# Rescheduling of the output-projection stage's head: finer-grained loads spread over the last attention group, and reordered Pool, Scalar and Vector work around the first two tiles

A Trainium2 kernel in raw Bass, reviewed for correctness before it was run.

## The reference

~~~python
import numpy as np
import jax
import jax.numpy as jnp
def _softmax(x, axis=-1):
    return jax.nn.softmax(x, axis=axis)
def _gelu(x):
    return jax.nn.gelu(x, approximate=True)
def _silu(x):
    return jax.nn.silu(x)
def _sigmoid(x):
    return jax.nn.sigmoid(x)
def _layernorm(x, axis=-1, eps=1e-05):
    m = jnp.mean(x, axis=axis, keepdims=True)
    v = jnp.var(x, axis=axis, keepdims=True)
    return (x - m) / jnp.sqrt(v + eps)
def _scatter_add(tgt, idx, src, axis=0):
    return tgt.at[idx].add(src)
def _segment_sum(src, seg, n):
    return jax.ops.segment_sum(src, seg, n)
kernel_name = 'mk_cond_seq_d1_seqx_r2_8a3083'
def setup_inputs(seed: int=0):
    np.random.seed(seed)
    _w = jnp.asarray
    def _rec_inputs():
        import jax
        import jax.numpy as jnp
        _rk = jax.random.key(seed)
        x = -0.0002928 + 1 * jax.random.normal(jax.random.fold_in(_rk, 1), (2, 2048, 512), jnp.float32)
        _lenS = 2048 - jax.random.randint(jax.random.fold_in(_rk, 7), (2,), 0, max(1, 2048 // 4) + 1, jnp.int32)
        _lenS2 = 2048 - jax.random.randint(jax.random.fold_in(_rk, 8), (2,), 0, max(1, 2048 // 4) + 1, jnp.int32)
        cond_1024 = 0.000887014 + 1.03683 * jax.random.normal(jax.random.fold_in(_rk, 11), (2, 512), jnp.float32)
        return (x, cond_1024)
    x, cond_1024 = _rec_inputs()
    def _L0_cond_setup():
        import jax, jax.numpy as jnp
        import numpy as np
        EPS = float(np.finfo(np.float32).eps)
        def _rmsnorm(x, g):
            return x * jax.lax.rsqrt(jnp.mean(x * x, axis=-1, keepdims=True) + EPS) * g
        def _silu(x):
            return x * jax.nn.sigmoid(x)
        def _swiglu(x):
            a, gate = jnp.split(x, 2, axis=-1)
            return a * _silu(gate)
        def _rope(x):
            T, hd = (x.shape[1], x.shape[-1])
            inv_freq = 1.0 / 10000.0 ** (jnp.arange(0, hd, 2, dtype=jnp.float32) / hd)
            ang = jnp.arange(T, dtype=jnp.float32)[:, None] * inv_freq[None, :]
            cos = jnp.cos(ang)[None, :, None, :]
            sin = jnp.sin(ang)[None, :, None, :]
            x0, x1 = (x[..., 0::2], x[..., 1::2])
            o0 = x0 * cos - x1 * sin
            o1 = x1 * cos + x0 * sin
            return jnp.stack([o0, o1], axis=-1).reshape(x.shape)
        def _mha(x, w_qkv, b_qkv, w_ao, b_ao, n_head):
            B, T, C = x.shape
            hd = C // n_head
            qkv = x @ w_qkv + b_qkv
            q, k, v = jnp.split(qkv, 3, axis=-1)
            q = _rope(q.reshape(B, T, n_head, hd)).transpose(0, 2, 1, 3)
            k = _rope(k.reshape(B, T, n_head, hd)).transpose(0, 2, 1, 3)
            v = v.reshape(B, T, n_head, hd).transpose(0, 2, 1, 3)
            attn = jnp.einsum('bhqd,bhkd->bhqk', q, k) * (1.0 / np.sqrt(hd))
            attn = jax.nn.softmax(attn, axis=-1)
            out = jnp.einsum('bhqk,bhkd->bhqd', attn, v)
            out = out.transpose(0, 2, 1, 3).reshape(B, T, C)
            return out @ w_ao + b_ao
        def _ffn(x, w_fc, b_fc, w_fo, b_fo):
            return _swiglu(x @ w_fc + b_fc) @ w_fo + b_fo
        key = jax.random.key(seed)
        ks = jax.random.split(key, 10)
        B, T, D, H = (2, 1024, 512, 16)
        s = 0.02
        return {'x': jax.random.normal(ks[0], (B, T, D), jnp.float32), 'time_emb': jax.random.normal(ks[1], (B, D), jnp.float32), 'g1': jnp.ones((D,), jnp.float32), 'g2': jnp.ones((D,), jnp.float32), 'w_qkv': jax.random.normal(ks[2], (D, 3 * D), jnp.float32) * s, 'b_qkv': jnp.zeros((3 * D,), jnp.float32), 'w_ao': jax.random.normal(ks[3], (D, D), jnp.float32) * s, 'b_ao': jnp.zeros((D,), jnp.float32), 'w_fc': jax.random.normal(ks[4], (D, 8 * D), jnp.float32) * s, 'b_fc': jnp.zeros((8 * D,), jnp.float32), 'w_fo': jax.random.normal(ks[5], (4 * D, D), jnp.float32) * s, 'b_fo': jnp.zeros((D,), jnp.float32), 'w_t1': jax.random.normal(ks[6], (D, 2 * D), jnp.float32) * s, 'b_t1': jnp.zeros((2 * D,), jnp.float32), 'w_t2': jax.random.normal(ks[7], (D, 4 * D), jnp.float32) * s, 'b_t2': jnp.zeros((4 * D,), jnp.float32)}
    _L0_cond_all = _L0_cond_setup()
    _L0_cond_in = {k: v for k, v in _L0_cond_all.items() if k in ('g1', 'g2', 'w_qkv', 'b_qkv', 'w_ao', 'b_ao', 'w_fc', 'b_fc', 'w_fo', 'b_fo', 'w_t1', 'b_t1', 'w_t2', 'b_t2')}
    del _L0_cond_all
    return {'x': x, 'cond_1024': cond_1024, 'L0_cond_g1': _L0_cond_in['g1'], 'L0_cond_g2': _L0_cond_in['g2'], 'L0_cond_w_qkv': _L0_cond_in['w_qkv'], 'L0_cond_b_qkv': _L0_cond_in['b_qkv'], 'L0_cond_w_ao': _L0_cond_in['w_ao'], 'L0_cond_b_ao': _L0_cond_in['b_ao'], 'L0_cond_w_fc': _L0_cond_in['w_fc'], 'L0_cond_b_fc': _L0_cond_in['b_fc'], 'L0_cond_w_fo': _L0_cond_in['w_fo'], 'L0_cond_b_fo': _L0_cond_in['b_fo'], 'L0_cond_w_t1': _L0_cond_in['w_t1'], 'L0_cond_b_t1': _L0_cond_in['b_t1'], 'L0_cond_w_t2': _L0_cond_in['w_t2'], 'L0_cond_b_t2': _L0_cond_in['b_t2']}
def reference(x, cond_1024, L0_cond_g1, L0_cond_g2, L0_cond_w_qkv, L0_cond_b_qkv, L0_cond_w_ao, L0_cond_b_ao, L0_cond_w_fc, L0_cond_b_fc, L0_cond_w_fo, L0_cond_b_fo, L0_cond_w_t1, L0_cond_b_t1, L0_cond_w_t2, L0_cond_b_t2):
    import jax
    import jax.numpy as jnp
    def _L0_cond_ref(x, time_emb, g1, g2, w_qkv, b_qkv, w_ao, b_ao, w_fc, b_fc, w_fo, b_fo, w_t1, b_t1, w_t2, b_t2):
        import jax, jax.numpy as jnp
        import numpy as np
        EPS = float(np.finfo(np.float32).eps)
        def _rmsnorm(x, g):
            return x * jax.lax.rsqrt(jnp.mean(x * x, axis=-1, keepdims=True) + EPS) * g
        def _silu(x):
            return x * jax.nn.sigmoid(x)
        def _swiglu(x):
            a, gate = jnp.split(x, 2, axis=-1)
            return a * _silu(gate)
        def _rope(x):
            T, hd = (x.shape[1], x.shape[-1])
            inv_freq = 1.0 / 10000.0 ** (jnp.arange(0, hd, 2, dtype=jnp.float32) / hd)
            ang = jnp.arange(T, dtype=jnp.float32)[:, None] * inv_freq[None, :]
            cos = jnp.cos(ang)[None, :, None, :]
            sin = jnp.sin(ang)[None, :, None, :]
            x0, x1 = (x[..., 0::2], x[..., 1::2])
            o0 = x0 * cos - x1 * sin
            o1 = x1 * cos + x0 * sin
            return jnp.stack([o0, o1], axis=-1).reshape(x.shape)
        def _mha(x, w_qkv, b_qkv, w_ao, b_ao, n_head):
            B, T, C = x.shape
            hd = C // n_head
            qkv = x @ w_qkv + b_qkv
            q, k, v = jnp.split(qkv, 3, axis=-1)
            q = _rope(q.reshape(B, T, n_head, hd)).transpose(0, 2, 1, 3)
            k = _rope(k.reshape(B, T, n_head, hd)).transpose(0, 2, 1, 3)
            v = v.reshape(B, T, n_head, hd).transpose(0, 2, 1, 3)
            attn = jnp.einsum('bhqd,bhkd->bhqk', q, k) * (1.0 / np.sqrt(hd))
            attn = jax.nn.softmax(attn, axis=-1)
            out = jnp.einsum('bhqk,bhkd->bhqd', attn, v)
            out = out.transpose(0, 2, 1, 3).reshape(B, T, C)
            return out @ w_ao + b_ao
        def _ffn(x, w_fc, b_fc, w_fo, b_fo):
            return _swiglu(x @ w_fc + b_fc) @ w_fo + b_fo
        n_head = 16
        tp = _swiglu(time_emb @ w_t1 + b_t1) @ w_t2 + b_t2
        shift1, scale1, shift2, scale2 = jnp.split(tp, 4, axis=-1)
        h = _rmsnorm(x, g1) * (1.0 + scale1[:, None, :]) + shift1[:, None, :]
        x = x + _mha(h, w_qkv, b_qkv, w_ao, b_ao, n_head)
        h = _rmsnorm(x, g2) * (1.0 + scale2[:, None, :]) + shift2[:, None, :]
        x = x + _ffn(h, w_fc, b_fc, w_fo, b_fo)
        return x
    x = _L0_cond_ref(x, cond_1024, L0_cond_g1, L0_cond_g2, L0_cond_w_qkv, L0_cond_b_qkv, L0_cond_w_ao, L0_cond_b_ao, L0_cond_w_fc, L0_cond_b_fc, L0_cond_w_fo, L0_cond_b_fo, L0_cond_w_t1, L0_cond_b_t1, L0_cond_w_t2, L0_cond_b_t2)
    return x
_drawn_inputs = setup_inputs
def setup_inputs(seed=0):
    import zlib
    import numpy as np
    out = dict(_drawn_inputs(seed))
    spreads = {'L0_cond_g1': (1.0, 0.6),
     'L0_cond_g2': (1.0, 0.559),
     'L0_cond_b_qkv': (0.0, 0.1),
     'L0_cond_b_ao': (0.0, 0.8),
     'L0_cond_b_fc': (0.0, 0.8),
     'L0_cond_b_fo': (0.0, 0.8),
     'L0_cond_b_t1': (0.0, 0.8),
     'L0_cond_b_t2': (0.0, 0.284)}
    factors = {'cond_1024': 3.461, 'L0_cond_w_t1': 3.496, 'L0_cond_w_t2': 3.227}
    for name, (base, spread) in spreads.items():
        noise = np.random.default_rng([zlib.crc32(name.encode()), seed]).standard_normal(out[name].shape)
        drawn = base * np.exp(spread * noise) if base else spread * noise
        out[name] = jnp.asarray(drawn.astype(out[name].dtype))
    for name, factor in factors.items():
        out[name] = (out[name] * factor).astype(out[name].dtype)
    return out
~~~

## The kernel before

This version passed the check below.

Parts that the change does not touch are left out, as marked.

~~~python
from contextlib import ExitStack
import concourse.bass as bass
from concourse import mybir
F32 = mybir.dt.float32
F32R = mybir.dt.float32r
ALU = mybir.AluOpType
ACT = mybir.ActivationFunctionType
AX = mybir.AxisListType
NB, T, D, H = 2, 2048, 512, 16
HD = D // H
F = 4 * D
P = 128
KT = D // P
TB = 512
SUB = TB // P
NJ = T // TB
GH = P // HD
NG = NB * H // GH
NK = T // P
UNITS = NG * NJ
EPS = 1.1920928955078125e-07
SCALE = 1.0 / HD ** 0.5
C_BT1, C_BT2, C_G1, C_G2, C_BQK, C_COND, C_BFC = 0, 8, 24, 28, 32, 40, 48
C_BV = C_BFC + 2 * F // P
C_ALL = C_BV + KT
# ... lines 26 to 28 left out
KB = 1024
BASE = 16512
class Memory:
# ... lines 32 to 37 left out
    def banks(self, *names):
        with ExitStack() as stack:
            return [stack.enter_context(self.nc.psum_tensor(f"{self.stage}_{name}", [P, n, 512], F32)) for name, n in names]
    def sem(self, name):
        return self.stack.enter_context(self.nc.semaphore(f"{self.stage}_{name}"))
def rms_newton(dve, ms, r, y, e, sqrt_done, n, own, base, rstd_ready):
# ... lines 44 to 49 left out
    dve.wait_ge(own, base + 3)
    dve.tensor_scalar(e[:], e[:], -0.5, 1.5, ALU.mult, ALU.add).then_inc(own, 1)
    dve.wait_ge(own, base + 4)
    dve.tensor_tensor(y[:], y[:], e[:], ALU.mult).then_inc(rstd_ready, 1)
def stage_a(nc, whole, io, keep, scratch, first):
# ... lines 55 to 97 left out
    NT = 2 * KT
    NP = NT // 2
    TILES = NB * NJ
    FIRST_AT = NJ
# ... lines 102 to 111 left out
    ORDER = ring()
    PLACE = {what: at for at, what in enumerate(ORDER)}
# ... lines 114 to 138 left out
    def sync(sp):
        for name, at, n in (("b_t1", C_BT1, 8), ("b_t2", C_BT2, 16), ("g1", C_G1, 4), ("g2", C_G2, 4), ("b_fc", C_BFC, 32)):
            sp.dma_start(rows[at:at + n, :], io[name].rearrange("(m p) -> m p", p=P)).then_inc(rows_in, 16)
        sp.dma_start(rows[C_BQK:C_BQK + 8, :], io["b_qkv"][0:2 * D].rearrange("(m p) -> m p", p=P)).then_inc(rows_in, 16)
        sp.dma_start(rows[C_BV:C_BV + KT, :], io["b_v"].rearrange("(m p) -> m p", p=P)).then_inc(rows_in, 16)
        sp.dma_start(rows[C_COND:C_COND + 8, :], io["cond"].rearrange("b (k p) -> (b k) p", p=P)).then_inc(rows_in, 16)
        for k in range(KT):
            sp.dma_start(wt1[:, k, :], io["w_t1"][k * P:(k + 1) * P, :]).then_inc(wt1_in[k], 16)
# ... lines 147 to 158 left out
        def store(name, src, ready, credit, done, blk, p):
            pair = NP * blk + p
            at = blk % NJ * TB
            for half in range(2):
                sp.wait_ge(ready, 2 * pair + half + 1 + credit)
                sp.dma_start(qk_out[name][p // 2, blk // NJ, p % 2, half, :, :, at:at + TB],
                             f32(src[:, p % 2, half, :])).then_inc(done[p % 2], 16)
        def load_x(blk):
            sp.wait_ge(xn_done, SUB * blk)
            sp.dma_start(x[:], xv[blk // NJ, blk % NJ]).then_inc(x_in, 16)
        load_x(1)
        load_tables(sp, 1)
        for blk in range(TILES):
# ... lines 172 to 188 left out
            if blk == 1:
                for name, src, done in (("ao_hi", ao_hi, aohi_done), ("ao_lo", ao_lo, aolo_done)):
                    sp.wait_ge(done, KT)
                    sp.dma_start(scratch[name].rearrange("p (k n) -> p k n", k=KT), f32(src[:])).then_inc(keep["ao_stored"], 16)
            if blk == 2:
                sp.wait_ge(keep["ao_stored"], 32)
# ... lines 195 to 200 left out
    def scalar(act):
        act.sem_inc(hhi_done, 2)
        act.dma_start(x[:], xv[0, 0]).then_inc(x_in, 16)
        def squares(n):
            act.wait_ge(x_in, 16 * (n + 1))
            if n:
                act.wait_ge(xT_done, KT * n)
# ... lines 208 to 242 left out
        for part in (slice(0, 2 * D), slice(2 * D, 3 * D)):
            for k in range(KT):
                if part.start == 0:
                    act.wait_ge(w_in[k], 16)
                    if k == 2:
                        read_back(0)
                act.activation(w_hi[:, k, part], wraw[:, k, part], ACT.Copy).then_inc(whi_done, 1)
        for c in range(KT):
            round_h(0, c)
        for blk in range(TILES):
# ... lines 253 to 263 left out
            if blk == 1:
                act.wait_ge(ao_in, 16)
                for k in range(KT):
                    act.activation(ao_hi[:, k, :], ao_f[:, k, :], ACT.Copy).then_inc(aohi_done, 1)
            for i in range(SUB):
                if blk + 1 < TILES and i % 2 == 0:
# ... lines 270 to 272 left out
    def gpsimd(pool):
# ... lines 274 to 282 left out
        for n in range(1, 2 * KT):
            k, part = n % KT, slice(2 * D, 3 * D) if n >= KT else slice(0, 2 * D)
            pool.wait_ge(whi_done, n + 1)
            if n == KT:
                pool.wait_ge(h_ready, KT + 2)
            pool.tensor_tensor(w_lo[:, k, part], wraw[:, k, part], f32(w_hi[:, k, part]), ALU.subtract).then_inc(wlo_ready, 1)
        def rotate(blk, p):
            pair = NP * blk + p
# ... lines 291 to 301 left out
        for blk in range(TILES):
# ... lines 303 to 311 left out
            if blk == 1:
                for k in range(KT):
                    pool.wait_ge(aohi_done, k + 1)
                    pool.tensor_tensor(ao_lo[:, k, :], ao_f[:, k, :], f32(ao_hi[:, k, :]), ALU.subtract).then_inc(aolo_done, 1)
                pool.wait_ge(aolo_done, KT)
    def vector(dve):
# ... lines 318 to 343 left out
        def means(n):
            dve.wait_ge(ss_done, n + 1)
            dve.tensor_scalar(ms[:], ss[:], 1.0 / D, EPS, ALU.mult, ALU.add).then_inc(ms_ready, 1)
        def rstd(n):
            rms_newton(dve, ms, root, y, e, sqrt_done, n + 1, own, 4 * n, rstd_ready)
        def modulate(n, lo=0, hi=KT + 1):
            s, b = n % 2, n // NJ
            for c in range(lo, hi):
                item = KT * n + c
                if c < KT:
# ... lines 354 to 356 left out
                    dve.tensor_scalar(hf[:, c % 2, :], bank(("t", n, c)), cond_ab[:, b, A1, c:c + 1],
                                      cond_ab[:, b, B1, c:c + 1], ALU.mult, ALU.add).then_inc(hf_ready, 1)
                if c:
                    dve.wait_ge(hhi_done, item + 2)
# ... lines 361 to 366 left out
        dve.tensor_copy(condz[:, :, 0:NB], cond).then_inc(cond_ready, 1)
        dve.tensor_reduce(pick[:], ident[:].rearrange("p (k r) -> p r k", r=HD)[:, 0:NB, :], AX.X, ALU.add).then_inc(cond_ready, 1)
        means(0)
        rstd(0)
# ... lines 371 to 375 left out
        dve.tensor_tensor(hb[:], ps_c[:, 1, 0:2 * KT * NB].rearrange("p (n b) -> p n b", b=NB),
                          chan[:, C_BT1:C_BT1 + 8].unsqueeze(2).broadcast_to([P, 8, NB]), ALU.add).then_inc(hb_ready, 1)
        dve.wait_ge(gate_ready, 1)
        dve.tensor_tensor(ztz[:, :, 0:NB], hb[:, 0:KT, :], gate[:], ALU.mult).then_inc(zt_ready, 1)
# ... lines 380 to 386 left out
        for blk in range(TILES):
            more = blk + 1 < TILES
            at = first["at"](blk - FIRST_AT)
            for t in range(NT):
# ... lines 391 to 394 left out
                for table, to in (((0, 0), (1, 3)), ((1, 1), (0, 2)))[half]:
                    dve.scalar_tensor_tensor(prod[:, p % 2, to, :], ps_qk[:, (NT * blk + t) % 3, :], chan[:, C_BQK + t:C_BQK + t + 1],
                                             tab[:, blk % 2, table, :], ALU.add, ALU.mult).then_inc(prod_ready, 1)
                if blk >= FIRST_AT:
                    first["vector"](dve, at[t], at[t + 1])
# ... lines 400 to 414 left out
    def tensor(pe):
# ... lines 416 to 441 left out
        pe.wait_ge(rows_in, 8 * 16)
        pe.transpose(ps_c[:, 0, 0:C_ALL], rows[:], ident[0:C_ALL, 0:C_ALL]).then_inc(rowsT, 1)
        pe.wait_ge(cond_ready, 2)
        for k in range(KT):
# ... lines 446 to 454 left out
        for blk in range(TILES):
# ... lines 456 to 458 left out
            for t in range(NT):
# ... lines 460 to 462 left out
                for k in range(KT):
                    if t == 0:
                        pe.wait_ge(h_ready, KT * blk + k + 1 + 2)
                        if blk == 0:
                            pe.wait_ge(whi_done, k + 1)
                            pe.wait_ge(wlo_ready if k else wlo_first, max(k, 1))
                    for w, h in ((w_hi, h_hi), (w_hi, h_lo), (w_lo, h_hi)):
                        last = pe.matmul(ps_qk[:, (NT * blk + t) % 3, :], w[:, k, t * P:(t + 1) * P], h[s][:, k, :],
# ... lines 471 to 498 left out
PAIRS = NK // 2 - 1
ADDS = PAIRS + 1
RING = 8
LEAD = 3
EARLY = 4
TURN_AT = 3
SUMS_AT = 4 * 8 + LEAD
# ... lines 506 to 509 left out
def stage_b(nc, whole, io, keep, scratch):
    m = Memory(nc, whole, "b")
    ident, ones = keep["ident"], keep["ones"]
    KR, QR = 3 * HD, 3 * HD + 2
# ... lines 514 to 534 left out
    ITEMS = GH * SUB * 4
    STEPS = GH * NK
    ORDER, TURN = ("smsmsmms", "msmsmsms"), 10
    PER = ITEMS // NK
    AHEAD = PER * (NK - TURN)
    D_AT = 7
    assert SUMS_AT == GH * (D_AT + 1) + LEAD and ITEMS == STEPS
    PLACES = ITEMS + AHEAD + 1
    TURNED = ITEMS + TURN_AT
# ... lines 544 to 554 left out
    def load_values(sp, G, i, half):
        part = slice(NK // 2 * half, NK // 2 * (half + 1))
        sp.dma_start(vg[i][:, part, :], scratch["v"][G][:, part, :]).then_inc(v_in[i], 16)
    def load_queries(sp, u):
        G, c, i = u // NJ, u % NJ, u % 4
        for r, src in enumerate((qk_hi, qk_hi, qk_lo)):
            sp.dma_start(f32(qs[i][r * HD:(r + 1) * HD, :, :]), src[0, G, :, :, c * TB:(c + 1) * TB]).then_inc(q_in[i], 16)
    def load_maxima(sp, n):
        i, qslot = n % 2, n % 4
        for row, (src, ready, credit) in enumerate(((m_hi, mhi_ready, 0), (m_lo, mlo_ready, 1))):
            sp.wait_ge(ready, n + 1 + credit)
            sp.dma_start(scratch["m"][i, row].rearrange("(r p) -> r p", p=P), f32(src[:])).then_inc(m_out, 16)
        sp.wait_ge(m_out, 32 * (n + 1))
        sp.dma_start(f32(qs[qslot][KR:QR, :, :]).rearrange("r h n -> r (h n)"), scratch["m"][i]).then_inc(m_in[i], 16)
    def first_loads(sp, tile):
        if tile >= 2:
# ... lines 571 to 636 left out
    def store_output(sp, n):
        sp.wait_ge(o_read, n + 1)
        G, c = (n - 1) // NJ, (n - 1) % NJ
        sp.dma_start(scratch["o"][G, :, c * TB:(c + 1) * TB], o_sb[:]).then_inc(o_stored, 16)
    def spread_denominators(sp, n):
        sp.wait_ge(d_read, n + 2)
        sp.dma_start(scratch["d"], d_sb[0:P:HD, :]).then_inc(d_out, 16)
        sp.wait_ge(d_out, 16 * (n + 2))
        if n > 1:
            sp.wait_ge(r_out, 16 * GH * (n - 1))
        sp.dma_start(dcol[:], scratch["d"].rearrange("h (r c) -> (h r) c", r=HD)).then_inc(dcol_in, 16)
    def store_reciprocals(sp, n):
        sp.wait_ge(recip, n)
        G, c = (n - 1) // NJ, (n - 1) % NJ
        dst = scratch["r"][G, :, c * TB:(c + 1) * TB].rearrange("h (r c) -> h r c", r=HD)
        for h in range(GH):
            sp.dma_start(dst[h], dcol[h * HD:(h + 1) * HD, :]).then_inc(r_out, 16)
    def outputs_stored(sp, n, reciprocals):
        sp.wait_ge(o_stored, 16 * (n + 2))
# ... lines 656 to 730 left out
    def add_pair(pool, u, n):
        pair_landed(pool, u, n)
        pool.wait_ge(pool_added, added(u, n) - 1)
        pool.tensor_tensor(acc[u % 2][:], acc[u % 2][:], pt[:, (2 * n + 3) % RING, :, :], ALU.add).then_inc(pool_added, 1)
    def gpsimd_late(pool, k):
        if k:
            pool.sem_inc(pool_added, 1)
        add_pair(pool, UNITS - 1, PAIRS - 2 + k)
    def gpsimd(pool, stage_a):
# ... lines 740 to 743 left out
        def first_pair(u):
            pool.wait_ge(p_ready, STEPS * (u + 1) + GH * 2)
            pool.wait_ge(d_ps, u + 1)
            pool.tensor_tensor(acc[u % 2][:], pt[:, 0, :, :], pt[:, 1, :, :], ALU.add).then_inc(pool_added, 1 if u else 2)
        def fold_pair(u, n):
            kt, g = 2 * n + 3, PAIRS * u + n
            pool.wait_ge(pv_done, NK * u + RING - 1 + kt + 1)
            pool.dma_start(pt[:, kt % RING, :, :], pt[:, (kt - 1) % RING, :, :], accum_op=ALU.add).then_inc(pair_in[g % 2], 16)
        for u in range(UNITS):
            first_pair(u)
# ... lines 754 to 876 left out
    def tensor_tail(pe):
        denominators(pe, UNITS)
    return {"first": first, "sync": sync, "sync_tail": sync_tail, "scalar": scalar, "scalar_tail": scalar_tail, "gpsimd": gpsimd, "gpsimd_late": gpsimd_late,
            "vector_early": vector_early, "vector": vector, "vector_tail": vector_tail, "tensor": tensor, "tensor_tail": tensor_tail,
            "store_output": store_output, "buffers_free": buffers_free, "outputs_stored": outputs_stored, "slot_free": slot_free, "st_done": st_done,
            "pv_done": pv_done, "p_ready": p_ready, "max_done": max_done, "mlo_ready": mlo_ready, "d_ps": d_ps, "d_read": d_read,
            "o_read": o_read, "STEPS": STEPS, "ITEMS": ITEMS}
def stage_e(nc, whole, io, keep, scratch, out, b):
    m = Memory(nc, whole, "e")
    NF = F // P // 2
    TILES = NB * NJ
    ident, chan, cond_ab = keep["ident"], keep["chan"], keep["cond_ab"]
    oa_f, oa = m.both("oa", [P, KT, TB], 0)
    ob_f, ob = m.both("ob", [P, KT, TB], 8 * KB)
    wo_hi = m.sb("wo_hi", [P, KT, D], 16 * KB, F32R)
    y = [m.sb(f"y{s}", [P, SUB, D], at * KB) for s, at in enumerate((24, 66))]
    raw1 = m.sb("raw1", [P, 2, 2, KT, P], 32 * KB)
    raw2 = m.sb("raw2", [P, 2, D], 40 * KB)
    bao, bfo = m.sb("bao", [P, D], 44 * KB), m.sb("bfo", [P, D], 46 * KB)
    wo_lo = m.sb("wo_lo", [P, KT, D], 50 * KB, F32R)
    h_hi = [m.sb(f"h_hi{s}", [P, KT, TB], at * KB, F32R) for s, at in enumerate((58, 194))]
    h_f, h_lo = zip(*(m.both(f"h_lo{s}", [P, KT, TB], at * KB) for s, at in enumerate((178, 186))))
# ... lines 899 to 905 left out
    ps_a, ps_g, ps_p, ps_y, ps_t = m.banks(("a", 1), ("g", 1), ("p", 1), ("y", SUB), ("t", 1))
    names = ("wo_in", "bias_in", "o_in", "on_ready", "ohi_ready", "olo_ready", "xb_ready", "ps_done",
             "x2_ready", "ss_done", "ms_ready", "sqrt_done", "own", "rstd_ready", "xn_done", "xT_done", "hf_ready",
             "hhi_done", "h_ready", "bf_ready", "w1hi_done", "w1_ready", "whi_done", "w_ready", "g_ps", "a_ps", "sg_ready", "uf_ready",
             "uhi_ready", "ulo_ready", "fo_done", "y_done")
    (wo_in, bias_in, o_in, on_ready, ohi_ready, olo_ready, xb_ready, ps_done, x2_ready, ss_done,
     ms_ready, sqrt_done, own, rstd_ready, xn_done, xT_done, hf_ready, hhi_done, h_ready, bf_ready, w1hi_done, w1_ready, whi_done,
     w_ready, g_ps, a_ps, sg_ready, uf_ready, uhi_ready, ulo_ready, fo_done, y_done) = (m.sem(n) for n in names)
    w_in, y_in, h_in, h_stored, y_stored = ([m.sem(f"{n}{s}") for s in range(2)] for n in
                                            ("w_in", "y_in", "h_in", "h_stored", "y_stored"))
    x_in = [[m.sem(f"x_in{s}{half}") for half in range(2)] for s in range(2)]
    STEPS, ITEMS = b["STEPS"], b["ITEMS"]
    w_fc = io["w_fc"].rearrange("(k p) (t f n) -> t f p k n", p=P, t=2, n=P)
    o_src = scratch["o"].rearrange("(b g) p n -> b p g n", b=NB)
    r_src = scratch["r"].rearrange("(b g) h n -> b h g n", b=NB)
    h_dram = {n: scratch[n].rearrange("(b c) p n -> b p c n", b=NB) for n in ("h_hi", "h_lo")}
    xv, yv, ov = (a.rearrange("b (j s p) c -> b j p s c", j=NJ, s=SUB) for a in (io["x"], scratch["y1"], out))
    GATE, VALUE = 1, 0
    P_AT, T_AT = 2, 5
    LAST = UNITS - 1
    HOME = NJ * (NG - 1)
    SECOND = [TILES - 1, TILES - 2] + [c + s for c in range(0, TILES - 2, 2) for s in (1, 0)]
    def rows(c):
        return slice(c % NJ * TB, (c % NJ + 1) * TB)
    def load_products(sp, c):
        sp.dma_start(oa_f[:], o_src[c // NJ, :, :, rows(c)]).then_inc(o_in, 16)
    def load_reciprocals(sp, c):
        for h in range(GH):
            sp.dma_start(ob_f[h * HD:(h + 1) * HD, :, :],
                         r_src[c // NJ, h:h + 1, :, rows(c)].broadcast_to([HD, KT, TB])).then_inc(o_in, 16)
    def load_outputs(sp, c):
        load_products(sp, c)
        load_reciprocals(sp, c)
    def load_x(sp, c):
        for half in range(2):
            part = slice(SUB // 2 * half, SUB // 2 * (half + 1))
            sp.dma_start(y[c % 2][:, part, :], xv[c // NJ, c % NJ][:, part, :]).then_inc(x_in[c % 2][half], 16)
    def load_first(sp, n):
        for t in range(2):
            sp.dma_start(raw1[:, n % 2, t], w_fc[t, n]).then_inc(w_in[n % 2], 16)
    def load_second(sp, n):
        sp.dma_start(raw2[:, n % 2, :], io["w_fo"][n * P:(n + 1) * P, :]).then_inc(w_in[n % 2], 16)
    def head_sync(sp, u, step):
        at = 3 * (u - HOME) + step
        if at == 0:
            b["outputs_stored"](sp, u, u - 1)
            load_products(sp, 0)
        if at == 1:
            load_reciprocals(sp, 0)
        if at in (3, 4):
            name, dst = (("ao_hi", wo_hi), ("ao_lo", wo_lo))[at - 3]
            sp.wait_ge(keep["ao_stored"], 32)
            sp.dma_start(f32(dst[:]), scratch[name].rearrange("p (k n) -> p k n", k=KT)).then_inc(wo_in, 16)
        if at == 5:
            load_x(sp, 0)
        if at in (6, 7):
            load_first(sp, at - 6)
        if at == 8:
            for name, dst in (("b_ao", bao), ("b_fo", bfo)):
                sp.dma_start(dst[:], io[name].rearrange("(o n) -> o n", o=1).broadcast_to([P, D])).then_inc(bias_in, 16)
            for n in range(2):
                load_second(sp, n)
        if at == 11:
            sp.wait_ge(ps_done, SUB)
            load_reciprocals(sp, 1)
    def sync(sp):
        for s in range(2):
            sp.sem_inc(y_stored[s], 64)
        def load_weights(n):
            sp.wait_ge(w_ready, n - 1)
            load_first(sp, n)
            load_second(sp, n)
        def store_y(dst, q, c):
            for i in range(SUB):
                sp.wait_ge(y_done, SUB * (q + 1) + i + 1)
                sp.dma_start(dst[c // NJ, c % NJ][:, i, :], y[c % 2][:, i, :]).then_inc(y_stored[c % 2], 16)
        b["store_output"](sp, UNITS)
        for n in range(2, NF):
            load_weights(n)
            if n == 2:
                sp.wait_ge(xT_done, KT)
                load_products(sp, 1)
            if n == 3:
                sp.wait_ge(b["st_done"], STEPS * (UNITS + 1))
                load_x(sp, 1)
        b["sync_tail"](sp)
        for q in range(TILES):
            if 0 < q < TILES - 1:
                store_y(yv, q - 1, q - 1)
                sp.wait_ge(y_stored[(q - 1) % 2], 64 * ((q - 1) // 2 + 2))
                load_x(sp, q + 1)
            if q < TILES - 2:
                sp.wait_ge(h_ready, KT * (q + 1))
                for name, src in (("h_hi", h_hi), ("h_lo", h_lo)):
                    sp.dma_start(h_dram[name][q // NJ, :, :, rows(q)], f32(src[q % 2][:])).then_inc(h_stored[q % 2], 16)
                sp.wait_ge(xT_done, KT * (q + 2))
                if q == NJ - 2:
                    b["outputs_stored"](sp, UNITS, UNITS)
                load_outputs(sp, q + 2)
        for n in range(NF, 2 * NF):
            load_weights(n)
        for r, c in enumerate(SECOND):
            q, s = TILES + r, c % 2
            if r + 2 < TILES:
                to = SECOND[r + 2]
                sp.wait_ge(a_ps, NF * (q + 1))
                for name, buf in (("h_hi", h_hi), ("h_lo", h_lo)):
                    sp.dma_start(f32(buf[s][:]), h_dram[name][to // NJ, :, :, rows(to)]).then_inc(h_in[s], 16)
            store_y(ov, q, c)
            if r + 2 < TILES:
                sp.wait_ge(y_stored[s], 64 * (NJ + r // 2 + 1))
                sp.dma_start(y[s][:], yv[to // NJ, to % NJ]).then_inc(y_in[s], 16)
        for s in range(2):
            sp.wait_ge(y_stored[s], 64 * 2 * NJ)
    def gpsimd(pool):
        def take_in(c):
            pool.wait_ge(o_in, 16 * (GH + 1) * (c + 1))
            for k in range(KT):
                pool.tensor_tensor(oa_f[:, k, :], oa_f[:, k, :], ob_f[:, k, :], ALU.mult).then_inc(on_ready, 1)
        def add_first(c):
            for i in range(SUB):
                if i % 2 == 0:
                    pool.wait_ge(x_in[c % 2][i // 2], 16 * (c // 2 + 1))
                pool.tensor_tensor(y[c % 2][:, i, :], y[c % 2][:, i, :], bao[:], ALU.add).then_inc(xb_ready, 1)
        def add_second(c):
            pool.wait_ge(xn_done, SUB * (c + 1))
            for i in range(SUB):
                pool.tensor_tensor(y[c % 2][:, i, :], y[c % 2][:, i, :], bfo[:], ALU.add).then_inc(bf_ready, 1)
        for c in range(1, TILES):
            take_in(c)
            if c == 1:
                b["gpsimd_late"](pool, 0)
            add_first(c)
            if c == 1:
                b["gpsimd_late"](pool, 1)
                add_second(0)
            add_second(c)
    def round_output(act, c, k):
        act.wait_ge(on_ready, KT * c + k + 1)
        act.activation(ob[:, k, :], oa_f[:, k, :], ACT.Identity, bias=chan[:, C_BV + k:C_BV + k + 1]).then_inc(ohi_ready, 1)
    def squares(act, c, i):
        act.wait_ge(x2_ready, SUB * c + i + 1)
        if c or i:
            act.wait_ge(ss_done, SUB * c + i)
        act.activation(junk[:], y[c % 2][:, i, :], ACT.Square, accum_out=ss[:, i:i + 1]).then_inc(ss_done, 1)
    def roots(act, c):
        act.wait_ge(ms_ready, c + 1)
        act.activation(root[:], ms[:], ACT.Sqrt).then_inc(sqrt_done, 1)
    def scale_rows(act, c):
        act.wait_ge(rstd_ready, c + 1)
        for i in range(SUB):
            act.activation(oa_f[:, i, :], y[c % 2][:, i, :], ACT.Copy, scale=rs[:, i:i + 1]).then_inc(xn_done, 1)
    def round_h(act, c, k):
        act.wait_ge(hf_ready, KT * c + k + 1)
        act.activation(h_hi[c % 2][:, k, :], h_f[c % 2][:, k, :], ACT.Copy).then_inc(hhi_done, 1)
    def round_first(act, n):
        act.wait_ge(w_in[n % 2], 48 * (n // 2 + 1))
        if n >= NF:
            act.wait_ge(fo_done, NF * (TILES - 1) + n - NF + 1 + 2)
        else:
            b["slot_free"](act, UNITS, n)
        act.activation(w1_hi[:, n % NF], raw1[:, n % 2], ACT.Copy).then_inc(w1hi_done, 1)
# ... lines 1068 to 1085 left out
    def scalar(act):
        act.sem_inc(sg_ready, 1)
        def split(n):
            round_first(act, n)
            round_second(act, n)
# ... lines 1091 to 1104 left out
        round_u(0, 0)
        split(2)
        for q in range(TILES):
            c, more = q + 1, q + 1 < TILES
            for f in range(NF):
                nq, nf = (q, f + 1) if f < NF - 1 else (q + 1, 0)
                if q == 0 and f == T_AT - 1:
                    b["scalar_tail"](act)
                if more and f == P_AT + 1:
                    squares(act, c, 1)
                if more and f == P_AT + 2:
                    squares(act, c, 3)
                    roots(act, c)
                gate(nq, nf, 0 if more or f < NF - 1 else 1)
                if more and f == P_AT:
                    squares(act, c, 0)
                if more and f == P_AT + 1:
                    squares(act, c, 2)
                if c == 1 and f == T_AT:
                    b["buffers_free"](act)
                if more and f in (T_AT, T_AT + 1):
                    round_h(act, c, 2 * (f - T_AT))
                round_u(nq, nf)
                if q == 0 and f == 0:
                    split(3)
                if more and f == 0:
                    for k in range(KT):
                        round_output(act, c, k)
                if more and f == P_AT + 2:
                    scale_rows(act, c)
                if more and f in (T_AT, T_AT + 1):
                    round_h(act, c, 2 * (f - T_AT) + 1)
                if q == 0 and 0 < f < NF - 3:
                    split(f + 3)
                if not more and f:
                    split(NF + f - 1)
        for r in range(TILES):
            q = TILES + r
            for f in range(NF):
                if f < NF - 1:
                    gate(q, f + 1, 1)
                    round_u(q, f + 1)
                elif r + 1 < TILES:
                    gate(q + 1, 0, 1)
                    round_u(q + 1, 0)
                if r == 0 and f == 0:
                    split(2 * NF - 1)
    def residual(dve, c, i, ps):
        dve.wait_ge(xb_ready, SUB * c + i + 1)
        dve.wait_ge(ps_done, SUB * c + i + 1)
        dve.tensor_tensor(y[c % 2][:, i, :], ps, y[c % 2][:, i, :], ALU.add).then_inc(x2_ready, 1)
    def statistics(dve, c):
        dve.wait_ge(ss_done, SUB * (c + 1))
        dve.tensor_scalar(ms[:], ss[:], 1.0 / D, EPS, ALU.mult, ALU.add).then_inc(ms_ready, 1)
        rms_newton(dve, ms, root, rs, e, sqrt_done, c + 1, own, 4 * c, rstd_ready)
    def modulate(dve, c, k, ps):
        dve.wait_ge(xT_done, KT * c + k + 1)
        dve.tensor_scalar(h_f[c % 2][:, k, :], ps, cond_ab[:, c // NJ, A2, k:k + 1],
                          cond_ab[:, c // NJ, B2, k:k + 1], ALU.mult, ALU.add).then_inc(hf_ready, 1)
    def split_h(dve, c, k):
        dve.wait_ge(hhi_done, KT * c + k + 1)
        dve.tensor_tensor(h_lo[c % 2][:, k, :], h_f[c % 2][:, k, :], f32(h_hi[c % 2][:, k, :]), ALU.subtract).then_inc(h_ready, 1)
    def lo_first(dve, n):
        dve.wait_ge(w1hi_done, n + 1)
        dve.tensor_tensor(w1_lo[:, n % NF], raw1[:, n % 2], f32(w1_hi[:, n % NF]), ALU.subtract).then_inc(w1_ready, 1)
    def lo_second(dve, n):
        dve.wait_ge(whi_done, n + 1)
        dve.tensor_tensor(w2_lo[:, n % NF], raw2[:, n % 2], f32(w2_hi[:, n % NF]), ALU.subtract).then_inc(w_ready, 1)
    def round_off(dve, c):
        for k in range(KT):
            dve.wait_ge(ohi_ready, KT * c + k + 1)
            dve.scalar_tensor_tensor(oa[:, k, :], oa_f[:, k, :], chan[:, C_BV + k:C_BV + k + 1], f32(ob[:, k, :]),
                                     ALU.add, ALU.subtract).then_inc(olo_ready, 1)
    def head_vector(dve, u, late):
        if u == LAST - 1 and not late:
            dve.wait_ge(o_in, 16 * (GH + 1))
            for k in range(KT):
                dve.tensor_tensor(oa_f[:, k, :], oa_f[:, k, :], ob_f[:, k, :], ALU.mult).then_inc(on_ready, 1)
        if u == LAST - 1 and late:
            round_off(dve, 0)
            dve.wait_ge(bias_in, 32)
            for i in range(SUB):
                if i % 2 == 0:
                    dve.wait_ge(x_in[0][i // 2], 16)
                dve.tensor_tensor(y[0][:, i, :], y[0][:, i, :], bao[:], ALU.add).then_inc(xb_ready, 1)
        if u == LAST and not late:
            for i in range(SUB):
                residual(dve, 0, i, ps_y[:, i, :])
            statistics(dve, 0)
        if u == LAST and late:
            dve.wait_ge(b["d_ps"], LAST + 2)
            for k in range(KT):
                modulate(dve, 0, k, ps_y[:, k, :])
                if k:
                    split_h(dve, 0, k - 1)
            split_h(dve, 0, KT - 1)
            lo_first(dve, 0)
    def vector(dve):
        dve.sem_inc(uf_ready, 1)
        dve.sem_inc(y_done, SUB)
        def split(n):
            lo_first(dve, n)
            lo_second(dve, n)
        def value(q, f, half):
            n = NF * q + f
            dve.wait_ge(a_ps, n + 1)
            dve.wait_ge(sg_ready, n + 1 + 1)
            t = C_BFC + half * NF + f
            u = u_f[:, f % 2, :]
            dve.scalar_tensor_tensor(u, ps_a[:, 0, :], chan[:, t:t + 1], u, ALU.add, ALU.mult).then_inc(uf_ready, 1)
            dve.wait_ge(uhi_ready, n + 1)
            dve.tensor_tensor(u_lo[:, f % 2, :], u, f32(u_hi[:, f % 2, :]), ALU.subtract).then_inc(ulo_ready, 1)
        def finish(q, c):
            dve.wait_ge(fo_done, NF * (q + 1) + 2)
            for i in range(SUB):
                dve.tensor_tensor(y[c % 2][:, i, :], ps_y[:, i, :], y[c % 2][:, i, :], ALU.add).then_inc(y_done, 1)
        lo_first(dve, 1)
        for n in range(2):
            lo_second(dve, n)
        value(0, 0, 0)
        split(2)
        for q in range(TILES):
            c, more = q + 1, q + 1 < TILES
            for f in range(NF):
                nq, nf = (q, f + 1) if f < NF - 1 else (q + 1, 0)
                if q == 0 and f == T_AT + 1:
                    b["vector_tail"](dve)
                if more and f in (P_AT, P_AT + 1):
                    residual(dve, c, 2 * (f - P_AT), ps_p[:, 0, :])
                if more and f == P_AT + 2:
                    statistics(dve, c)
                if more and f in (T_AT, T_AT + 1):
                    k = 2 * (f - T_AT)
                    if k:
                        split_h(dve, c, k - 1)
                    elif c == 1:
                        dve.wait_ge(b["d_ps"], UNITS + 2)
                    else:
                        dve.wait_ge(h_stored[c % 2], 32 * (c // 2))
                        dve.wait_ge(a_ps, NF * q)
                    modulate(dve, c, k, ps_t[:, 0, :])
                    split_h(dve, c, k)
                value(nq, nf, 0 if more or f < NF - 1 else 1)
                if more and f == 1:
                    round_off(dve, c)
                if more and f in (P_AT, P_AT + 1):
                    residual(dve, c, 2 * (f - P_AT) + 1, ps_p[:, 0, :])
                if more and f in (T_AT, T_AT + 1):
                    modulate(dve, c, 2 * (f - T_AT) + 1, ps_t[:, 0, :])
                if more and f == T_AT + 1:
                    split_h(dve, c, KT - 1)
                if q == 0 and f + 3 < NF:
                    split(f + 3)
                if not more and f:
                    split(NF + f - 1)
            dve.wait_ge(bf_ready, SUB * (q + 1))
            finish(q, q)
        for r, c in enumerate(SECOND):
            q = TILES + r
            for f in range(NF):
                if f < NF - 1:
                    value(q, f + 1, 1)
                elif r + 1 < TILES:
                    value(q + 1, 0, 1)
                if r == 0 and f == 0:
                    split(2 * NF - 1)
            if r >= 2:
                dve.wait_ge(y_in[c % 2], 16 * (r // 2))
            finish(q, c)
    def projection(pe, c, i, n, ps):
        k, (o, w) = n // 3, ((ob, wo_hi), (ob, wo_lo), (oa, wo_hi))[n % 3]
        last = pe.matmul(ps, o[:, k, i * P:(i + 1) * P], w[:, k, :], start=n == 0, stop=n == 3 * KT - 1)
        if n == 3 * KT - 1:
            last.then_inc(ps_done, 1)
    def transposes(pe, c, k, ps):
        for i in range(SUB):
            last = pe.transpose(ps[:, i * P:(i + 1) * P], oa_f[:, i, k * P:(k + 1) * P], ident[:])
        last.then_inc(xT_done, 1)
    def head_tensor(pe, u, kt, slot):
        if u == LAST and 0 < kt < 9:
            at = 6 * (kt - 1) + (0, 2, 3, 5)[slot]
            if at == 0:
                pe.wait_ge(wo_in, 32)
                pe.wait_ge(olo_ready, KT)
                pe.wait_ge(b["max_done"], ITEMS * (UNITS + 1))
                pe.wait_ge(b["mlo_ready"], UNITS + 1)
            for n in range(at, at + (2, 1, 2, 1)[slot]):
                projection(pe, 0, n // 12, n % 12, ps_y[:, n // 12, :])
    def head_turned(pe, u, kt):
        if u == LAST and kt in (13, 14):
            pe.wait_ge(xn_done, SUB)
            for k in (2 * kt - 26, 2 * kt - 25):
                pe.wait_ge(x2_ready, k + 1)
                transposes(pe, 0, k, ps_y[:, k, :])
    def tensor(pe):
        pe.sem_inc(fo_done, 2)
        def attention_out(c, i):
            pe.wait_ge(olo_ready, KT * (c + 1))
            if c == 2 and i == 0:
                pe.wait_ge(b["d_read"], UNITS + 2)
            pe.wait_ge(x2_ready, SUB * c + i)
# ... lines 1306 to 1313 left out
        def hidden(q, c, f, t, half):
            n = NF * q + f
            pe.wait_ge(w1_ready, NF * half + f + 1)
            ps, free, done = ((ps_g, sg_ready, g_ps) if t == GATE else (ps_a, uf_ready, a_ps))
            pe.wait_ge(free, n + 1)
            i = 0
# ... lines 1320 to 1338 left out
        for q in range(TILES):
            c, more = q + 1, q + 1 < TILES
            for f in range(NF):
                nq, nc, nf = (q, q, f + 1) if f < NF - 1 else (q + 1, c if more else SECOND[0], 0)
                half = 0 if more or f < NF - 1 else 1
                if more and f == NF - 1:
# ... lines 1345 to 1368 left out
def build(nc, io, out):
    scratch = {}
    for name, shape in (("qk_hi", (2, NG, P, T)), ("qk_lo", (2, NG, P, T)), ("v", (NG, P, NK, P)), ("o", (NG, P, T)),
                        ("h_hi", (NG, P, T)), ("h_lo", (NG, P, T)),
                        ("y1", (NB, T, D)), ("m", (2, 2, GH * TB)), ("ao_hi", (P, KT * D)), ("ao_lo", (P, KT * D)), ("d", (GH, TB)), ("r", (NG, GH, T))):
        scratch[name] = nc.dram_tensor(f"scratch_{name}", shape, F32, kind="Internal").ap()
# ... lines 1375 to 1410 left out
_INS = {"x": "x", "cond": "cond_1024"} | {
    n: f"L0_cond_{n}" for n in ("g1", "g2", "w_qkv", "b_qkv", "w_ao", "b_ao", "w_fc", "b_fc", "w_fo", "b_fo",
                                "w_t1", "b_t1", "w_t2", "b_t2")}
def _rotary_tables():
# ... lines 1415 to 1417 left out
    return tuple(np.ascontiguousarray(np.tile(f(angle), (2 * GH, 1)).astype(np.float32)) for f in (np.cos, np.sin))
# ... lines 1419 to 1422 left out
def kernel(**inputs):
# ... lines 1424 to 1433 left out
    for name, a in arrays.items():
        io[name[3:]] = nc.dram_tensor(name, a.shape, mybir.dt.from_np(a.dtype), kind="ExternalInput").ap()
    io["b_v"] = io["b_qkv"][2 * D:3 * D]
    out = nc.dram_tensor("out", (NB, T, D), F32, kind="ExternalOutput").ap()
# ... lines 1438 to 1441 left out
~~~

## The change

The change smooths DMA traffic while the last attention units run. Products, output weights and x are loaded in halves, one piece per `head_sync` step, and tile 1's reciprocals move to the start of the stage's own `sync`. Counts are adjusted to match. On the compute side, tile 1's rounding and remainder move ahead of the weight split at `f == 0`, the first of Pool's last two softmax-sum adds moves behind the residual bias, and Vector splits the first FFN weight block before it modulates tile 0.

~~~diff
--- before.py
+++ after.py
@@ -926,21 +926,22 @@
     HOME = NJ * (NG - 1)
     SECOND = [TILES - 1, TILES - 2] + [c + s for c in range(0, TILES - 2, 2) for s in (1, 0)]
     def rows(c):
         return slice(c % NJ * TB, (c % NJ + 1) * TB)
-    def load_products(sp, c):
-        sp.dma_start(oa_f[:], o_src[c // NJ, :, :, rows(c)]).then_inc(o_in, 16)
-    def load_reciprocals(sp, c):
-        for h in range(GH):
+    def load_products(sp, c, half):
+        part = slice(KT // 2 * half, KT // 2 * (half + 1))
+        sp.dma_start(oa_f[:, part, :], o_src[c // NJ, :, part, rows(c)]).then_inc(o_in, 16)
+    def load_reciprocals(sp, c, half):
+        for h in (2 * half, 2 * half + 1):
             sp.dma_start(ob_f[h * HD:(h + 1) * HD, :, :],
                          r_src[c // NJ, h:h + 1, :, rows(c)].broadcast_to([HD, KT, TB])).then_inc(o_in, 16)
     def load_outputs(sp, c):
-        load_products(sp, c)
-        load_reciprocals(sp, c)
-    def load_x(sp, c):
         for half in range(2):
-            part = slice(SUB // 2 * half, SUB // 2 * (half + 1))
-            sp.dma_start(y[c % 2][:, part, :], xv[c // NJ, c % NJ][:, part, :]).then_inc(x_in[c % 2][half], 16)
+            load_products(sp, c, half)
+            load_reciprocals(sp, c, half)
+    def load_x(sp, c, half):
+        part = slice(SUB // 2 * half, SUB // 2 * (half + 1))
+        sp.dma_start(y[c % 2][:, part, :], xv[c // NJ, c % NJ][:, part, :]).then_inc(x_in[c % 2][half], 16)
     def load_first(sp, n):
         for t in range(2):
             sp.dma_start(raw1[:, n % 2, t], w_fc[t, n]).then_inc(w_in[n % 2], 16)
     def load_second(sp, n):
@@ -948,27 +949,26 @@
     def head_sync(sp, u, step):
         at = 3 * (u - HOME) + step
         if at == 0:
             b["outputs_stored"](sp, u, u - 1)
-            load_products(sp, 0)
-        if at == 1:
-            load_reciprocals(sp, 0)
-        if at in (3, 4):
-            name, dst = (("ao_hi", wo_hi), ("ao_lo", wo_lo))[at - 3]
+        if at in (0, 1):
+            load_products(sp, 0, at)
+        if at in (2, 3):
+            load_reciprocals(sp, 0, at - 2)
+        if at in (4, 5, 6, 7):
+            part = slice(KT // 2 * (at % 2), KT // 2 * (at % 2 + 1))
+            name, dst = (("ao_hi", wo_hi), ("ao_lo", wo_lo))[at // 2 - 2]
             sp.wait_ge(keep["ao_stored"], 32)
-            sp.dma_start(f32(dst[:]), scratch[name].rearrange("p (k n) -> p k n", k=KT)).then_inc(wo_in, 16)
-        if at == 5:
-            load_x(sp, 0)
-        if at in (6, 7):
-            load_first(sp, at - 6)
+            sp.dma_start(f32(dst[:, part, :]), scratch[name].rearrange("p (k n) -> p k n", k=KT)[:, part, :]).then_inc(wo_in, 16)
         if at == 8:
             for name, dst in (("b_ao", bao), ("b_fo", bfo)):
                 sp.dma_start(dst[:], io[name].rearrange("(o n) -> o n", o=1).broadcast_to([P, D])).then_inc(bias_in, 16)
-            for n in range(2):
-                load_second(sp, n)
-        if at == 11:
-            sp.wait_ge(ps_done, SUB)
-            load_reciprocals(sp, 1)
+            load_x(sp, 0, 0)
+        if at == 9:
+            load_x(sp, 0, 1)
+        if at in (10, 11):
+            load_first(sp, at - 10)
+            load_second(sp, at - 10)
     def sync(sp):
         for s in range(2):
             sp.sem_inc(y_stored[s], 64)
         def load_weights(n):
@@ -979,22 +979,28 @@
             for i in range(SUB):
                 sp.wait_ge(y_done, SUB * (q + 1) + i + 1)
                 sp.dma_start(dst[c // NJ, c % NJ][:, i, :], y[c % 2][:, i, :]).then_inc(y_stored[c % 2], 16)
         b["store_output"](sp, UNITS)
+        sp.wait_ge(ps_done, SUB)
+        for half in range(2):
+            load_reciprocals(sp, 1, half)
         for n in range(2, NF):
             load_weights(n)
             if n == 2:
                 sp.wait_ge(xT_done, KT)
-                load_products(sp, 1)
+                for half in range(2):
+                    load_products(sp, 1, half)
             if n == 3:
                 sp.wait_ge(b["st_done"], STEPS * (UNITS + 1))
-                load_x(sp, 1)
+                for half in range(2):
+                    load_x(sp, 1, half)
         b["sync_tail"](sp)
         for q in range(TILES):
             if 0 < q < TILES - 1:
                 store_y(yv, q - 1, q - 1)
                 sp.wait_ge(y_stored[(q - 1) % 2], 64 * ((q - 1) // 2 + 2))
-                load_x(sp, q + 1)
+                for half in range(2):
+                    load_x(sp, q + 1, half)
             if q < TILES - 2:
                 sp.wait_ge(h_ready, KT * (q + 1))
                 for name, src in (("h_hi", h_hi), ("h_lo", h_lo)):
                     sp.dma_start(h_dram[name][q // NJ, :, :, rows(q)], f32(src[q % 2][:])).then_inc(h_stored[q % 2], 16)
@@ -1018,9 +1024,9 @@
         for s in range(2):
             sp.wait_ge(y_stored[s], 64 * 2 * NJ)
     def gpsimd(pool):
         def take_in(c):
-            pool.wait_ge(o_in, 16 * (GH + 1) * (c + 1))
+            pool.wait_ge(o_in, 16 * (GH + 2) * (c + 1))
             for k in range(KT):
                 pool.tensor_tensor(oa_f[:, k, :], oa_f[:, k, :], ob_f[:, k, :], ALU.mult).then_inc(on_ready, 1)
         def add_first(c):
             for i in range(SUB):
@@ -1033,12 +1039,13 @@
                 pool.tensor_tensor(y[c % 2][:, i, :], y[c % 2][:, i, :], bfo[:], ALU.add).then_inc(bf_ready, 1)
         for c in range(1, TILES):
             take_in(c)
             if c == 1:
-                b["gpsimd_late"](pool, 0)
+                pool.wait_ge(olo_ready, KT * 2)
             add_first(c)
             if c == 1:
-                b["gpsimd_late"](pool, 1)
+                for k in range(2):
+                    b["gpsimd_late"](pool, k)
                 add_second(0)
             add_second(c)
     def round_output(act, c, k):
         act.wait_ge(on_ready, KT * c + k + 1)
@@ -1124,13 +1131,13 @@
                     b["buffers_free"](act)
                 if more and f in (T_AT, T_AT + 1):
                     round_h(act, c, 2 * (f - T_AT))
                 round_u(nq, nf)
-                if q == 0 and f == 0:
-                    split(3)
                 if more and f == 0:
                     for k in range(KT):
                         round_output(act, c, k)
+                if q == 0 and f == 0:
+                    split(3)
                 if more and f == P_AT + 2:
                     scale_rows(act, c)
                 if more and f in (T_AT, T_AT + 1):
                     round_h(act, c, 2 * (f - T_AT) + 1)
@@ -1174,32 +1181,35 @@
         for k in range(KT):
             dve.wait_ge(ohi_ready, KT * c + k + 1)
             dve.scalar_tensor_tensor(oa[:, k, :], oa_f[:, k, :], chan[:, C_BV + k:C_BV + k + 1], f32(ob[:, k, :]),
                                      ALU.add, ALU.subtract).then_inc(olo_ready, 1)
+    def add_bias(dve, which):
+        for i in which:
+            if i % 2 == 0:
+                dve.wait_ge(x_in[0][i // 2], 16)
+            dve.tensor_tensor(y[0][:, i, :], y[0][:, i, :], bao[:], ALU.add).then_inc(xb_ready, 1)
     def head_vector(dve, u, late):
         if u == LAST - 1 and not late:
-            dve.wait_ge(o_in, 16 * (GH + 1))
+            dve.wait_ge(o_in, 16 * (GH + 2))
             for k in range(KT):
                 dve.tensor_tensor(oa_f[:, k, :], oa_f[:, k, :], ob_f[:, k, :], ALU.mult).then_inc(on_ready, 1)
         if u == LAST - 1 and late:
             round_off(dve, 0)
             dve.wait_ge(bias_in, 32)
-            for i in range(SUB):
-                if i % 2 == 0:
-                    dve.wait_ge(x_in[0][i // 2], 16)
-                dve.tensor_tensor(y[0][:, i, :], y[0][:, i, :], bao[:], ALU.add).then_inc(xb_ready, 1)
+            add_bias(dve, (0, 1))
         if u == LAST and not late:
+            add_bias(dve, (SUB - 2, SUB - 1))
             for i in range(SUB):
                 residual(dve, 0, i, ps_y[:, i, :])
             statistics(dve, 0)
         if u == LAST and late:
             dve.wait_ge(b["d_ps"], LAST + 2)
+            lo_first(dve, 0)
             for k in range(KT):
                 modulate(dve, 0, k, ps_y[:, k, :])
                 if k:
                     split_h(dve, 0, k - 1)
             split_h(dve, 0, KT - 1)
-            lo_first(dve, 0)
     def vector(dve):
         dve.sem_inc(uf_ready, 1)
         dve.sem_inc(y_done, SUB)
         def split(n):
@@ -1244,9 +1254,9 @@
                         dve.wait_ge(a_ps, NF * q)
                     modulate(dve, c, k, ps_t[:, 0, :])
                     split_h(dve, c, k)
                 value(nq, nf, 0 if more or f < NF - 1 else 1)
-                if more and f == 1:
+                if more and f == (0 if q == 0 else 1):
                     round_off(dve, c)
                 if more and f in (P_AT, P_AT + 1):
                     residual(dve, c, 2 * (f - P_AT) + 1, ps_p[:, 0, :])
                 if more and f in (T_AT, T_AT + 1):
@@ -1283,9 +1293,9 @@
     def head_tensor(pe, u, kt, slot):
         if u == LAST and 0 < kt < 9:
             at = 6 * (kt - 1) + (0, 2, 3, 5)[slot]
             if at == 0:
-                pe.wait_ge(wo_in, 32)
+                pe.wait_ge(wo_in, 64)
                 pe.wait_ge(olo_ready, KT)
                 pe.wait_ge(b["max_done"], ITEMS * (UNITS + 1))
                 pe.wait_ge(b["mlo_ready"], UNITS + 1)
             for n in range(at, at + (2, 1, 2, 1)[slot]):
~~~

## The check

The check is the build for the chip, then a run in the instruction-level simulator with its race detector on. The run must end, and the outputs must be finite and agree with the reference within bounds. The ways it can end:

A. it passes
B. a data race: two accesses to the same memory (SBUF, PSUM or DRAM) that nothing orders, a PSUM bank conflict among them
C. a semaphore race: a wait that different increments can meet, or an increment or clear that is not ordered with a wait and can change what the wait sees
D. deadlock or hang: instructions wait on each other for ever, whether the build finds the cycle, the simulator stops, or the run times out
E. NaN or inf turns up in an output or on the way
F. wrong values: finite, but they differ from the reference by more than the check allows
G. a read of memory that was never written or still holds another tile's data, or an access out of bounds
H. the build refuses the kernel: no space, an operand or instruction that the hardware rules do not allow, or a check of the builder such as low-precision accumulation
I. the chip stops the program with an error

## The review, before the run

**Load counts.** A tile now raises `o_in` by two product DMAs and four reciprocal DMAs, 6 × 16 = 96. Both waits use `16 * (GH + 2)` with GH = 4, which is 96. Tile 1's loads follow `sp.wait_ge(ps_done, SUB)`, so they cannot feed tile 0's wait. Tile 2's loads follow `xT_done` ≥ 8, after Pool consumed tile 1. `wo_in` gets four DMAs and PE waits for 64. `w_in[n % 2]` still gets 48 per block.

**Slices.** At 4..7, `at // 2 - 2` gives hi, hi, lo, lo and `at % 2` gives the half. Product halves cover k 0–1 and 2–3. Reciprocal halves cover h 0–1 and 2–3. All shapes agree.

**Reuse of attention memory.** HOME is 28, and every moved head load is issued at the same step as before or later, so no stage-b buffer is overwritten earlier. Tile 1's `ob_f` still waits for `ps_done`, and `oa_f` for `xT_done`.

**Head deadlines.**
- Products and reciprocals end at step 3 (unit 29); Vector needs them in unit 30.
- Weights end at step 7 (unit 30); PE needs them in unit 31.
- `load_x(0, 0)` sits directly behind the bias loads at step 8, which Vector already waited for at that place.
- `load_x(0, 1)` is step 9 (unit 31, step 0), and Vector needs it in its early head call of unit 31. By the `outputs_stored(sp, u, u - 1)` call, step 0 follows `store_output(u)` and needs only the reciprocals of the previous unit. That call should not depend on Vector's later work, though the sync loop is left out.

**Tile 1 order.** NF = 8. At q = 0, f = 0, Scalar runs `round_u(0,1)`, `round_output(1)`, `split(3)`. Vector runs `value(0,1)`, `round_off(1)`, `split(3)`. The orders match. The condition `f == (0 if q == 0 else 1)` fires once per q.

**Pool.** `gpsimd_late` now waits behind `olo_ready` ≥ 8 and x of tile 1.
- Its adds are n = 5 and 6, reading ring slots 5 and 7. Those slots should gate `round_first(5)` at f = 2 and `round_first(7)` at f = 4.
- Blocks 0–2, split before `round_output(1)`, need at most add n = 3 and the landing of pair 4, so no cycle forms.
- x of tile 1 needs only `w_ready` ≥ 2 and `st_done`.
- PE's last denominators appear to come after tile 1's projection: `attention_out` waits for `d_read` only at c = 2. They therefore fall after f = 3, long after Vector's f = 0 work.

**Credit in `pool_added`.** `pool.sem_inc(pool_added, 1)` now directly follows the first late add. The second add's own wait needs both increments, so `acc` is safe. A Scalar wait for the first add alone could in principle be met by the credit. The earlier version had no completion wait between the two either, only the bias adds.

**Other ordering.** The four `xb_ready` increments for tile 0 precede Pool's, through `olo_ready`. `add_bias` and `residual` update y in place, with `xb_ready` between them. `bao` was waited for in unit 30. Numerics are unchanged.

**Least trusted place.** `lo_first(dve, 0)` now precedes `modulate(dve, 0, k, ...)`. It waits for `w1hi_done` ≥ 1, so Scalar must run `round_first(0)` before `round_h(0, 0)`, which itself waits for `hf_ready` from the modulate. If the left-out Scalar head has the opposite order, the two engines block for ever. `round_first(0)` also needs step 10 in unit 31, which must not wait on Vector work after that call. The free-slot wait in `round_first` fits an early call, since slot 0 frees after key tile 8, while the transposes come at 13 and 14. The write to `w1_lo[:, 0]` is covered by `w1hi_done` if it shares ring slot 0, as the sizes suggest (8 KiB per block and per slot).

Chances: A 0.78, B 0.05, C 0.04, D 0.10, E 0.005, F 0.01, G 0.01, H 0.004, I 0.001.

Forecast: A.

## The result

The version failed with a semaphore race.

~~~text
SemaphoreRace: Activation (I-7598) waits for semaphore $127 b_pool_added >= 264, which can be met by Pool (I-10096) (incremented it to 264) and also by Pool (I-10096) (incremented it to 264), Pool (I-10097) (incremented it to 265), Pool (I-10100) (incremented it to 266): on hardware the wait may pass after either.
~~~

## The repair

A later version passed the same check. Against the failing version:

~~~diff
--- before.py
+++ after.py
@@ -728,18 +728,19 @@
         read_products(act, UNITS)
     def scalar_tail(act):
         read_denominators(act, UNITS)
     def add_pair(pool, u, n):
         pair_landed(pool, u, n)
         pool.wait_ge(pool_added, added(u, n) - 1)
         pool.tensor_tensor(acc[u % 2][:], acc[u % 2][:], pt[:, (2 * n + 3) % RING, :, :], ALU.add).then_inc(pool_added, 1)
     def gpsimd_late(pool, k):
         if k:
+            pool.wait_ge(pool_added, added(UNITS - 1, PAIRS - 2))
             pool.sem_inc(pool_added, 1)
         add_pair(pool, UNITS - 1, PAIRS - 2 + k)
     def gpsimd(pool, stage_a):
         pool.sem_inc(pool_added, ADDS)
         stage_a["finished"](pool)
         stage_a["stored"](pool, NB * NJ - 1)
         fill_ones(pool, 1)
         def first_pair(u):
             pool.wait_ge(p_ready, STEPS * (u + 1) + GH * 2)
~~~

## Why

The failing lines are the pair of late calls on Pool, which the change put back to back: `for k in range(2): b["gpsimd_late"](pool, k)`. The call with k = 0 issues the late add n = 5, which ends in `.then_inc(pool_added, 1)`. The call with k = 1 begins with `pool.sem_inc(pool_added, 1)`, a bare credit, and then issues add n = 6.

The counts fit the message. PAIRS = 7, ADDS = 8 and UNITS = 32.
- The opening `pool.sem_inc(pool_added, ADDS)` gives 8.
- Thirty-two units of one first add and seven pair adds give 256, and `first_pair(0)` gives one more.
- With the late credit the total is 266.

The last three increments are therefore add n = 5 to 264, the credit to 265 and add n = 6 to 266. These are I-10096, I-10097 and I-10100. The numbers 10096 and 10097 are adjacent, so no instruction stands between the add and the credit.

Scalar's I-7598 waits for 264, which is meant to say that add n = 5 has finished. The credit carries no wait for that add, so nothing orders its increment behind the add's completion. Before either lands the semaphore is at 263, and the credit alone could lift it to 264. The value 264 then no longer names one producer, and this is what the checker reports.

In the version that passed, the order was late call 0, `add_first(c)`, late call 1. Four Pool adds on `y[1]` and their two `x_in` waits stood between add n = 5 and the credit. The change moved the first late call behind `add_first` as well, and that spacing vanished. No wait in the printed code ordered the credit behind that add even then; presumably the neighbouring work supplied whatever order the checker accepted.

The repair is one line: `pool.wait_ge(pool_added, added(UNITS - 1, PAIRS - 2))`, placed in front of the credit. The body of `added` is left out, but its arguments name add n = 5, which the count puts at 264. The credit can now be raised only after that add has completed, so 264 can come only from the add. This is a true ordering and not a way of quieting the checker. It is the whole difference between the failing and the passing version, so the halved loads, the Scalar and Vector reordering and the new counts for `o_in` and `wo_in` did not have to be undone.

Three things stay open.
- What I-7598 protects is not shown. `round_first` calls `b["slot_free"](act, UNITS, n)`, and add n = 5 reads `pt[:, (2 * n + 3) % RING, :, :]`, slot 5, so the wait in front of block 5's rounding is the likely one.
- The exact rule by which the checker accepted the earlier spacing is not shown.
- Restoring the earlier order of the two late calls around `add_first` might also pass; not run.

## On a chip

It could do harm: the Trainium skill's page "PSUM — Partial Sum Buffer" says that semaphore operations are sequencer instructions, and that the sequencer waits only for earlier work to be dispatched, so the credit could land while add n = 5 is still running. Scalar could then pass its wait early and, if that wait guards the add's ring slot as inferred, overwrite `pt` data still being read and spoil the last unit's softmax sums. No chip run is shown.

## The review in hindsight

The review found the place and gave it away. It wrote: "A Scalar wait for the first add alone could in principle be met by the credit." That is the fault the tool reported, yet it gave C 0.04 and forecast A.

The step that went wrong is the next sentence: "The earlier version had no completion wait between the two either, only the bias adds." The earlier pass was taken as cover, although those bias adds were exactly what the change removed from between the add and the credit.

The review had also said that the slot read by add n = 5 "should gate `round_first(5)`", so it already had a likely Scalar wait for the first add alone. Writing out 263, then add or credit to 264, would have shown two producers for that wait. "The second add's own wait needs both increments, so `acc` is safe" cannot be checked, because the body of `added` is left out, and even if it holds it closes only Pool's wait.

The deadlock suspicion on `lo_first(dve, 0)` did not come true: the repaired version keeps that order and passed.

## What to carry to other kernels

When a change moves calls that share a semaphore, look for bare `sem_inc` credits and check whether each one is ordered behind the increment before it. For every waiter on another engine, ask whether the credit alone could reach its value while the real producer is still running. If work that stood between a producer and a credit is moved away, an earlier pass says nothing about the new order. Where the credit could do so, put a wait for the producer's own value in front of it, and check that no other increment can reach that value.
